# A change to a kernel

A Trainium2 kernel in raw Bass. Each change is traced through the code before it is run; then its result is given, and at the end why.

## The inputs

The reference program's inputs, by name, type and shape:

~~~text
x: float32 [6250, 128]
src: int32 [106250]
dst: int32 [106250]
edge_type_4: int32 [106250]
edge_weight: float32 [106250]
L0_gnn_W: float32 [128, 128]
L0_gnn_b: float32 [128]
L1_gnn_W1: float32 [4, 256, 128]
L1_gnn_b1: float32 [4, 128]
L1_gnn_W2: float32 [4, 128, 128]
L1_gnn_b2: float32 [4, 128]
L1_gnn_W_ih: float32 [384, 128]
L1_gnn_W_hh: float32 [384, 128]
L1_gnn_b_ih: float32 [384]
L1_gnn_b_hh: float32 [384]
~~~

## The kernel

This version passes the check below. Parts that the changes do not touch are left out, as marked.

~~~python
from contextlib import ExitStack
import numpy as np
import concourse.bass as bass
from concourse import mybir
from concourse.alu_op_type import AluOpType as ALU
F32 = mybir.dt.float32
BF16 = mybir.dt.bfloat16
I32 = mybir.dt.int32
ACT = mybir.ActivationFunctionType
AX = mybir.AxisListType.X
P = 128
WIN = 32
GT = 4
PR = 2
GP = GT // PR
NG = 4
UT = GT * NG
CW = 125
LAG = 3
FAR = 1.0e6
EPS = 1e-5
MAGIC = 12582912.0
def gnn_program(nc, x, src, dst, etype, eweight, W0, b0, W1, b1, W2, b2, Wih, Whh, bih, bhh, out):
    N, D = x.shape
    E = src.shape[0]
    T = W1.shape[0]
    KEYS = WIN * T
    NCH = N // CW
    NTILE = -(-E // P)
    NB = -(-NTILE // UT)
    NT = NB * UT
    NBLK = 4
    PB = NT // PR // NBLK
    NCOL = NT + UT
    NW = -(-N // WIN)
    NPAD = NW * WIN
    LASTB = NPAD - WIN
    NPC = 5
    PCH = NCH // NPC
    assert NBLK * PB * PR == NT and PB <= P
    assert D == P and KEYS == P and NCH * CW == N and CW <= P and NCH % NPC == 0
    h0_tab = nc.dram_tensor("h0_tab", [N, D], F32).ap()
    p_tab = nc.dram_tensor("p_tab", [N, T * D], F32).ap()
# ... lines 44 to 49 left out
    with ExitStack() as ctx:
        def sb(name, shape, dt=F32):
# ... lines 52 to 54 left out
        xs = sb("xs", [P, NCH, D])
        accs = sb("accs", [P, NPAD * T])
        acc0 = accs[:, 0:NPAD]
        cnt = accs[0:T + 1, NPAD:2 * NPAD]
        A0 = 2 * NPAD
# ... lines 60 to 62 left out
        ECOL = NBLK * PR * P
        assert A0 + 10 * ECOL <= NPAD * T
        dst_i, src_i, typ_i = tmp(0, I32), tmp(1, I32), tmp(2, I32)
        w_a, src_a, typ_a, rel_a, key_a, src4_a, cap_a = (tmp(n) for n in range(3, 10))
        edge0 = sb("edge0", [P, 3 * NT])
        rel_t, typ_t, w_t = (edge0[:, k * NT:(k + 1) * NT] for k in range(3))
        key_t = sb("key_t", [P, NT])
# ... lines 70 to 72 left out
        base_f = sb("base_f", [PB, NBLK])
        base_i = sb("base_i", [PB, NBLK + 1], I32)
        oct_f = sb("oct_f", [PB, 4])
# ... lines 76 to 80 left out
        badp = sb("badp", [P, 2])
# ... lines 82 to 85 left out
        nought = sb("nought", [P, 1])
        flag_i = sb("flag_i", [1, 1], I32)
        ident = sb("ident", [P, P])
        ones = sb("ones", [P, P])
        iota = sb("iota", [P, KEYS])
# ... lines 91 to 106 left out
        hot = sb("hot", [P, NG, GT, KEYS])
        hotT = sb("hotT", [P, 2, GT * P])
# ... lines 109 to 117 left out
        st = sb("st", [P, 3, T * D])
# ... lines 119 to 121 left out
        x1s = st[0:CW, 0, 2 * P:3 * P]
        w_raw = qwin[:, :, :, :].rearrange("p a b d -> p (a b) d")[:, 0:7, :]
        zrows = rows[:, 0, :, :].rearrange("p t d -> p (t d)")
        xstats = rows[0:CW, 1, :, :].rearrange("p t d -> p (t d)")[:, 0:NCH * 6].rearrange("p (c k) -> p c k", k=6)
# ... lines 126 to 133 stand in the diff
        R0, R1 = 10, 12
        FW = D + T + 1
        NOCT = NT // (NBLK * PR)
        GO = NGRP // NOCT
        sums0 = accs[0:CW, 0:(NCH + 1) * FW].rearrange("p (c f) -> p c f", f=FW)
        F0 = (NCH + 1) * FW
        assert NOCT == PB and F0 + R0 * GT * FW <= A0
        from_t = nodehot[0:CW, :, :, :].rearrange("p a b n -> p (a b n)")[:, 0:NOCT]
        next_t = nodehot[0:CW, :, :, :].rearrange("p a b n -> p (a b n)")[:, NOCT:2 * NOCT]
        def slot0(k):
            return accs[:, F0 + k * GT * FW:F0 + (k + 1) * GT * FW].rearrange("p (t f) -> p t f", f=FW)
# ... lines 145 to 153 left out
        stf = st[:, :, :].rearrange("p a b -> p (a b)")
        gru = stf[:, 0:5 * CW].rearrange("p (a b) -> p a b", a=5)
        o_st = stf[:, 2 * T * D:2 * T * D + D]
        pb = [ctx.enter_context(nc.psum_tensor(f"bank{i}", [P, 512], F32)) for i in range(8)]
# ... lines 158 to 170 stand in the diff
        s_g0 = [sem(f"s_gather0_{q}") for q in range(R0)]
        s_g1 = [sem(f"s_gather1_{q}") for q in range(R1)]
        s_ld = [sem(f"s_ld{q}") for q in range(2)]
        s_q = [sem(f"s_qwin{q}") for q in range(NG)]
        class Steps:
# ... lines 176 to 183 left out
            def done(self, ins):
                ins.then_inc(self.sem, 1)
# ... lines 186 to 199 left out
        def bcast(ap, n):
            return ap.unsqueeze(2).to_broadcast([ap.shape[0], ap.shape[1], n])
        def mid(ap, n):
            return ap.unsqueeze(1).to_broadcast([ap.shape[0], n, ap.shape[1]])
        def load_edges(eng, ap, to, pads, ev):
            flat = to.rearrange("p g e -> p (g e)")
            eng.dma_start(flat[0:LR, :], ap[0:LR * OCT].rearrange("(p e) -> p e", e=OCT)).then_inc(s[ev], 16)
            eng.wait_ge(s["pads"], pads)
# ... lines 208 to 221 stand in the diff
                           (w2, W2.rearrange("t f g -> f t g"))):
                eng.dma_start(to[:, :, :], ap).then_inc(s["w12_in"], 16)
            eng.dma_start(b2s[:, :], b2).then_inc(s["w12_in"], 16)
            eng.wait_ge(s["prep"], 5)
            with nc.allow_non_contiguous_dma(reason="one column of 104 numbers"):
                eng.dma_start(base_tab[0:NT // PR].rearrange("(p g) -> p g", p=PB), base_i[:, 0:NBLK]).then_inc(s["baseout"], 16)
                eng.dma_start(base_tab[NT // PR:].rearrange("(p a) -> p a", a=1), base_i[:, NBLK:]).then_inc(s["baseout"], 16)
# ... lines 229 to 231 left out
            eng.dma_start(q_tab[N:NPAD, :], zrows[0:NPAD - N, :]).then_inc(s["st_q"], 16)
            for k in ("st_c", "st_h", "st_p", "upd_st"):
                eng.sem_inc(s[k], 16)
        def act_prologue(eng):
# ... lines 236 to 246 left out
            eng.activation(tiny[:, 1:2], tiny[:, 0:1], ACT.Sqrt)
        def act_weights(eng):
            eng.wait_ge(s["wT"], 1)
            eng.activation(w0t[:, :], pb[0][:, 0:D], ACT.Copy)
            eng.activation(wih[:, :, :].rearrange("p k d -> p (k d)"), pb[0][:, D:4 * D], ACT.Copy)
            eng.activation(whh[:, :, :].rearrange("p k d -> p (k d)"), pb[1][:, 0:3 * D], ACT.Copy)
# ... lines 253 to 267 stand in the diff
                    ins = eng.activation(
                        to[:, 0:NT].rearrange("e (p k) -> e k p", k=2 * HK)[:, k * HK:(k + 1) * HK, :],
                        pb[b + k][:, 0:half].rearrange("e (k p) -> e k p", k=HK), ACT.Copy)
                ins.then_inc(s["preC"], 1)
        def act_wrap(eng, to, copied):
            eng.wait_ge(s["preC"], copied)
            eng.activation(to[:, NT:], to[:, 0:UT], ACT.Copy).then_inc(s["wrap"], 1)
        def pe_prologue(eng):
            eng.wait_ge(s["const"], 3)
            eng.wait_ge(s["scan"], 1)
            eng.matmul(pb[4][:, 0:1], ones[0:PB, :], badp[0:PB, 0:1], start=True, stop=True).then_inc(s["flagsum"], 1)
            eng.wait_ge(s["oct"], 1)
            eng.matmul(pb[5][:, 0:PB], ones[0:PB, :], oct_d[:, :], start=True, stop=True).then_inc(s["rows_out"], 1)
# ... lines 281 to 288 left out
        def pe_edges(eng):
            eng.wait_ge(s["prep"], 1)
            for n, (a, k, v) in enumerate(((src_a, "floats", 1), (typ_a, "floats", 2), (rel_a, "rel_in", 1),
                                           (w_a, "w_in", EDGES_IN), (src4_a, "keys_in", 1), (key_a, "keys_in", 2))):
                eng.wait_ge(s[k], v)
                if n == 0:
# ... lines 295 to 301 stand in the diff
                                        a[:, k // PR, k % PR * P:(k % PR + 1) * P], ident[0:PB, 0:PB])
                ins.then_inc(s["preT"], 1)
        def pool_prologue(eng):
# ... lines 305 to 307 left out
            eng.affine_select(out=ident[:, :], in_=ones[:, :], compare_op=ALU.is_equal, fill=0.0, base=0,
# ... lines 309 to 317 left out
        def pool_edges(eng):
            eng.memset(accs[:, 0:F0], 0.0).then_inc(s["sums_zero"], 1)
        in_order = [0]
        def seq(eng, ins):
            in_order[0] += 1
            ins.then_inc(s["step"], 1)
            eng.wait_ge(s["step"], in_order[0])
# ... lines 325 to 329 left out
        def dve_scan(eng):
# ... lines 331 to 348 left out
            eng.tensor_reduce(badp[0:PB, 0:1], bad[:, :, :], mybir.AxisListType.XY, ALU.max).then_inc(s["scan"], 1)
        def dve_octets(eng):
            seq(eng, eng.tensor_scalar(oct_f[:, 2:3], oct_f[:, 1:2], float(CW), None, ALU.mult))
            seq(eng, eng.tensor_tensor(oct_f[:, 3:4], oct_f[:, 0:1], oct_f[:, 2:3], ALU.subtract))
            eng.tensor_scalar(oct_d[:, :], ident[0:PB, 0:PB], oct_f[:, 3:4], None, ALU.mult).then_inc(s["oct"], 1)
        def dve_flag(eng):
            eng.wait_ge(s["flagsum"], 1)
            seq(eng, eng.tensor_scalar(badp[:, 0:1], pb[4][:, 0:1], 0.5, None, ALU.is_gt))
            eng.tensor_copy(flag_i[:, :], badp[0:1, 0:1]).then_inc(s["prep"], 1)
            eng.tensor_scalar(badp[:, 1:2], badp[:, 0:1], -1.0, 1.0, ALU.mult, ALU.add).then_inc(s["prep"], 1)
            eng.wait_ge(s["prep"], 2)
            eng.tensor_scalar(base_f[:, :], base_f[:, :], badp[0:PB, 1:2], None, ALU.mult).then_inc(s["prep"], 1)
            seq(eng, eng.tensor_scalar(oct_f[:, 1:3], oct_f[:, 1:3], badp[0:PB, 1:2], None, ALU.mult))
# ... lines 362 to 383 stand in the diff
            var, sq, r = mv[0:CW, 1:2], sd[0:CW, :], rs[0:CW, :]
            apart(eng)
            S.done(eng.bn_stats(stats[0:CW, 0, :], src_rows))
# ... lines 387 to 396 left out
            S.done(eng.reciprocal(r, sq))
            S.wait(eng, "half", c)
            S.done(eng.tensor_scalar(r, r, 2.0, None, ALU.mult))
            S.wait(eng, "rstd", c)
            S.done(eng.tensor_scalar(to, src_rows, mv[0:CW, 0:1], r, ALU.subtract, ALU.mult))
# ... lines 402 to 459 stand in the diff
                    step(j, n, q, w, NG - q if last else NG)
            with eng.Fori(0, NW) as w:
# ... lines 462 to 483 left out
        def pairs_in(eng, key, g, back=0, p=0):
            eng.wait_ge(s[key], g.pair + (RING * GP - back * GP + p))
        def bases(eng, pair, many, top=LASTB):
# ... lines 487 to 497 left out
        def l0_pool(eng):
# ... lines 499 to 506 left out
            eng.wait_ge(s["sums_zero"], 1)
            eng.memset(accs[:, 0:A0], 0.0).then_inc(s["zero"], 1)
            def step(j, n, q, w, left):
# ... lines 510 to 512 left out
                for t in range(GT):
                    k = g.slot * GT + t
                    eng.indirect_dma_start(G[:, g.slot, t, :], None, h0_tab,
                                           bass.IndirectOffsetOnAxis(rowno[:, 0, k:k + 1], 0)).then_inc(s_g0[g.slot], 16)
            layer(eng, step, lambda c, pairs, k: None, sweep_end=sweep_end)
        def l0_dve(eng):
# ... lines 519 to 524 stand in the diff
            def hots(g):
                cols = bass.ds(g.col, GT)
                eng.wait_ge(*grp("out0", g, NG))
                eng.tensor_tensor(typew[:, g.slot, :, 0:T], mid(iota[:, 0:T], GT), bcast(typ_t[:, cols], T), ALU.is_equal)
                eng.tensor_copy(typew[:, g.slot, :, T:T + 1], w_t[:, cols].unsqueeze(2))
                eng.tensor_tensor(nodehot[:, g.slot], mid(iota[:, 0:WIN], GT), bcast(rel_t[:, cols], WIN),
                                  ALU.is_equal).then_inc(s["dv0"], 1)
                eng.wait_ge(s["dv0"], g.gi + 1)
                eng.tensor_tensor(nodew[:, g.slot], nodehot[:, g.slot], bcast(w_t[:, cols], WIN),
                                  ALU.mult).then_inc(s["hot0"], 1)
            AHEAD = 2
            def step(j, n, q, w, left):
# ... lines 537 to 539 left out
                eng.wait_ge(*grp("out0", g))
# ... lines 541 to 548 left out
                    eng.tensor_tensor(a, o[0:T + 1, 256 + p * WIN:256 + (p + 1) * WIN], a, ALU.add).then_inc(s["acc0"], 1)
# ... lines 550 to 571 left out
        def l0_act(eng):
# ... lines 573 to 576 left out
            def chunk(c, pairs, k):
                cols = bass.ds(c * CW, CW)
# ... lines 579 to 600 left out
        def l0_pe(eng):
            eng.sem_inc(s["out0"], RING)
# ... lines 603 to 606 left out
            def step(j, n, q, w, left):
# ... lines 608 to 616 left out
                for t in range(GT):
                    p = t // PR
                    ins = eng.matmul(o[0:T + 1, 256 + p * WIN:256 + (p + 1) * WIN], typew[:, g.slot, t, :],
# ... lines 620 to 659 left out
        ALL_STORED = 16 + 16 * NCH
# ... lines 661 to 766 left out
            eng.sem_inc(s["tc1"], RING)
# ... lines 768 to 802 left out
        def l1_pe(eng):
# ... lines 804 to 810 left out
            def turn(g):
                eng.wait_ge(*grp("hot1", g))
                eng.wait_ge(*grp("tc1", g, 2))
                for t in range(GT):
                    ins = eng.transpose(pb[g.two][:, t * P:(t + 1) * P], hot[:, g.slot, t, :], ident[:, :])
                ins.then_inc(s["tr1"], 1)
            def expand(g):
# ... lines 818 to 820 left out
                for t in range(GT):
                    ins = eng.matmul(pb[2 + g.two][:, t * D:(t + 1) * D], hotT[:, g.two, t * P:(t + 1) * P],
                                     qwin[:, g.slot, t // PR, :], start=True, stop=True)
                ins.then_inc(s["exp1"], 1)
            def sums(g):
                eng.wait_ge(*grp("relu1", g))
                pairs_in(eng, "acc1", g, back=1)
                for t in range(GT):
                    p = t // PR
                    ins = eng.matmul(pb[4 + g.two][:, p * KEYS:(p + 1) * KEYS], rows[:, g.two, t, :], hot[:, g.slot, t, :],
# ... lines 831 to 870 left out
        def chunk_at(g, after):
            c, r = divmod(g - after, NG)
            c -= LAG
            return c if r == 0 and 0 <= c < NCH else None
        STEPS0 = NGRP + 8
        STEPS1 = NGRP + 6
        def f0_pool(eng):
            h0_stored(eng)
            eng.wait_ge(s["preT"], 6)
            eng.wait_ge(s["preC"], 1)
            for g in range(NGRP):
                if g >= R0:
                    eng.wait_ge(s["out0"], g - R0 + 1)
                for t in range(GT):
                    k = g * GT + t
                    eng.indirect_dma_start(slot0(g % R0)[:, t, 0:D], None, h0_tab,
                                           bass.IndirectOffsetOnAxis(src_t[:, k:k + 1], 0)).then_inc(s_g0[g % R0], 16)
        def f0_dve(eng):
# ... lines 889 to 912 stand in the diff
                eng.wait_ge(s["c_x1"], c + 1)
                seq(eng, eng.bn_stats(stats[0:CW, 0, :], xc))
                seq(eng, eng.bn_aggr(mv[0:CW, :], stats[0:CW, 0, :]))
                eng.tensor_scalar(var, var, EPS, None, ALU.add).then_inc(s["c_var"], 1)
            def normalize(c):
                xc, var, sq, r = xs[0:CW, c, :], mv[0:CW, 1:2], sd[0:CW, :], rs[0:CW, :]
                eng.wait_ge(s["c_var"], c + 1)
                eng.wait_ge(s["c_sqrt"], c + 1)
                seq(eng, eng.reciprocal(r, sq))
                seq(eng, eng.scalar_tensor_tensor(sq, r, var, sq, ALU.mult, ALU.add))
                seq(eng, eng.reciprocal(r, sq))
                if c:
                    eng.wait_ge(s["c_hT"], c)
                eng.tensor_scalar(st[0:CW, 0, P:2 * P], xc, mv[0:CW, 0:1], r, ALU.subtract, ALU.mult).then_inc(s["c_nrm"], 1)
            def q_out(c):
                eng.wait_ge(s["c_q"], c + 1)
                eng.wait_ge(s["st_q"], c * 16 + 16)
                eng.tensor_tensor(st[0:CW, 2, :], pb[5][0:CW, :], b1r[0:CW, :], ALU.add).then_inc(s["c_qe"], 1)
            def gather_sums(o, b):
# ... lines 932 to 938 stand in the diff
                ins.then_inc(s["acc0"], 1)
            hots(0)
            hots(1)
# ... lines 942 to 964 stand in the diff
                    eng.wait_ge(s["c_w0"], c)
                eng.wait_ge(s["st_c"], c * 16 + 16)
                eng.activation(st[:, 0, 0:CW], pb[6][:, 0:CW], ACT.Copy)
                eng.activation(g_cnt[0:T, :], pb[6][0:T, 128:128 + CW], ACT.Copy).then_inc(s["c_agg"], 1)
            def root(c):
                eng.wait_ge(s["c_var"], c + 1)
                eng.activation(sd[0:CW, :], mv[0:CW, 1:2], ACT.Sqrt).then_inc(s["c_sqrt"], 1)
            def hidden(c):
                eng.wait_ge(s["c_hT"], c + 1)
                if c:
                    eng.wait_ge(s["c_q"], c)
                eng.wait_ge(s["st_h"], c * 16 + 16)
                eng.activation(h1s, pb[4][:, 0:CW], ACT.Relu, scale=2.0).then_inc(s["c_h1"], 1)
            def p_out(c):
                eng.wait_ge(s["c_p"], c + 1)
                eng.wait_ge(s["st_p"], c * 16 + 16)
# ... lines 981 to 988 stand in the diff
                    root(c)
                if (c := chunk_at(g, 4)) is not None:
                    hidden(c)
                if (c := chunk_at(g, 5)) is not None:
                    p_out(c)
                    clear(c)
                if NGRP - R0 < g <= NGRP:
                    eng.wait_ge(s["out0"], g)
                    eng.activation(slot0((g - 1) % R0), nought[:, :].to_broadcast([P, GT * FW]).rearrange("p (t f) -> p t f", f=FW),
                                   ACT.Copy).then_inc(s["zeroed"], 1)
            eng.wait_ge(s["acc0"], NOCT)
            rest = sums0[:, NCH, :]
            eng.activation(rest, nought[0:CW, :].to_broadcast([CW, FW]), ACT.Copy).then_inc(s["zeroed"], 1)
            gap = accs[:, F0 + R0 * GT * FW:A0]
            eng.activation(gap, nought[:, :].to_broadcast([P, A0 - F0 - R0 * GT * FW]), ACT.Copy).then_inc(s["zeroed"], 1)
        def f0_pe(eng):
            eng.wait_ge(s["preC"], 6)
            eng.wait_ge(s["sets"], 1)
            eng.wait_ge(s["w12_in"], W12_IN)
            def group(g):
# ... lines 1009 to 1019 stand in the diff
                eng.wait_ge(s["acc0"], ready(c) // GO)
                if c:
                    eng.wait_ge(s["c_agg"], c)
                eng.transpose(pb[6][:, 0:CW], sums0[:, c, 0:D], ident[0:CW, 0:CW])
                eng.transpose(pb[6][0:T, 128:128 + CW], sums0[:, c, D:D + T], ident[0:CW, 0:CW]).then_inc(s["c_turn"], 1)
            def w0(c):
                eng.wait_ge(s["c_agg"], c + 1)
                if c:
                    eng.wait_ge(s["c_x1"], c)
                eng.matmul(pb[6][0:CW, 256:256 + D], st[:, 0, 0:CW], w0t[:, :], start=True, stop=True).then_inc(s["c_w0"], 1)
            def turned(c):
                eng.wait_ge(s["c_nrm"], c + 1)
                if c:
                    eng.wait_ge(s["c_h1"], c)
                eng.transpose(pb[4][:, 0:CW], st[0:CW, 0, P:2 * P], ident[0:CW, 0:CW]).then_inc(s["c_hT"], 1)
            def p_rows_of(c):
                eng.wait_ge(s["c_h1"], c + 1)
# ... lines 1037 to 1046 left out
            for g in range(STEPS0):
# ... lines 1048 to 1057 left out
                if (c := chunk_at(g, 5)) is not None:
                    p_rows_of(c)
        def f0_sp(eng):
            for c in range(NCH):
                eng.wait_ge(s["c_agg"], c + 1)
                eng.dma_start(c_tab[c * T:(c + 1) * T, :], g_cnt[0:T, :]).then_inc(s["st_c"], 16)
# ... lines 1064 to 1076 stand in the diff
                for t in range(GT):
                    k = g * GT + t
                    eng.indirect_dma_start(slot1(g % R1)[:, t, :], None, p_rows,
# ... lines 1080 to 1086 stand in the diff
                for p in range(GP):
                    b = base[g % 2 * GP + p]
                    eng.dma_start(qwin[:, g % NG, p, :], q_rows[bass.ds(b * T, KEYS), :]).then_inc(s_q[g % NG], 16)
# ... lines 1090 to 1097 left out
            for g in range(-2, STEPS1):
# ... lines 1099 to 1104 left out
                if (c := chunk_at(g, 5)) is not None:
                    finished(c)
            eng.wait_ge(s["upd_st"], 16 * NCH + 16)
        def f1_dve(eng):
            h0_stored(eng)
# ... lines 1110 to 1116 stand in the diff
                eng.wait_ge(s_g1[g % R1], 16 * GT * (g // R1 + 1))
                if g >= 2:
                    eng.wait_ge(s["out1"], g - 1)
                eng.tensor_tensor(rows[:, g % 2], pb[2 + g % 2][:, :].rearrange("p (t d) -> p t d", d=D), slot1(g % R1),
                                  ALU.add).then_inc(s["sum1"], 1)
            d, n_, z, r = gru[:, 4, :], gru[:, 3, :], gru[:, 2, :], gru[:, 1, :]
            def candidate(c):
# ... lines 1124 to 1127 left out
                eng.tensor_tensor(d, pb[7][:, 0:CW], d, ALU.add).then_inc(s["u_pre"], 1)
            def blend(c):
# ... lines 1130 to 1132 left out
                eng.tensor_tensor(d, d, n_, ALU.add).then_inc(s["u_new"], 1)
            def add_x(c):
                eng.wait_ge(s["u_out"], c + 1)
                eng.wait_ge(s["upd_st"], c * 16 + 16)
                eng.tensor_tensor(o_st[0:CW, :], pb[7][0:CW, 256:256 + D], xs[0:CW, c, :], ALU.add).then_inc(s["u_add"], 1)
            for g in range(-3, STEPS1):
# ... lines 1139 to 1142 left out
                if (c := chunk_at(g, 4)) is not None:
                    add_x(c)
                if (c := chunk_at(g, 2)) is not None:
                    candidate(c)
                if (c := chunk_at(g, 3)) is not None:
# ... lines 1148 to 1154 stand in the diff
                    eng.wait_ge(s["out1"], g + 1)
                    for p in range(GP):
                        if g or p:
                            eng.wait_ge(s["acc1"], g * GP + p)
                        a = accs[:, bass.ds(base[g % NG * GP + p] * T, KEYS)]
                        eng.tensor_tensor(a, pb[4 + g % 2][:, p * KEYS:(p + 1) * KEYS], a, ALU.add).then_inc(s["acc1"], 1)
        def f1_act(eng):
            eng.activation(tiny[:, 1:2], tiny[:, 0:1], ACT.Sigmoid)
            def hot_copy(g):
# ... lines 1164 to 1170 stand in the diff
            def agg_copy(c):
                eng.wait_ge(s["u_agg"], c + 1)
                if c:
                    eng.wait_ge(s["u_gate"], c)
                eng.activation(gru[:, 0, :], pb[6][:, 0:CW], ACT.Copy).then_inc(s["u_aggc"], 1)
# ... lines 1176 to 1186 left out
            for g in range(-2, STEPS1):
# ... lines 1188 to 1195 left out
                if (c := chunk_at(g, 2)) is not None:
                    tanh(c)
        def f1_pe(eng):
            eng.wait_ge(s["acc0"], NOCT)
            for k in ("c_x1", "c_h1", "c_pe", "c_qe"):
# ... lines 1201 to 1210 stand in the diff
                eng.wait_ge(s_q[g % NG], 16 * GP * (g // NG + 1))
                if g >= 2:
                    eng.wait_ge(s["sum1"], g - 1)
                for t in range(GT):
                    ins = eng.matmul(pb[2 + g % 2][:, t * D:(t + 1) * D], hotT[:, g % 2, t * P:(t + 1) * P],
                                     qwin[:, g % NG, t // PR, :], start=True, stop=True)
                ins.then_inc(s["exp1"], 1)
            def sums(g):
# ... lines 1219 to 1221 left out
                for t in range(GT):
                    p = t // PR
                    ins = eng.matmul(pb[4 + g % 2][:, p * KEYS:(p + 1) * KEYS], rows[:, g % 2, t, :], hot[:, g % NG, t, :],
                                     start=t % PR == 0, stop=t % PR == PR - 1)
                ins.then_inc(s["out1"], 1)
# ... lines 1227 to 1272 left out
        block = ctx.enter_context(nc.Block())
        @block.sync
# ... lines 1275 to 1293 stand in the diff
        def _(eng):
            pe_prologue(eng)
# ... lines 1296 to 1298 left out
        def _(eng):
            dve_pads(eng)
            dve_scan(eng)
# ... lines 1302 to 1317 stand in the diff
def kernel(**inputs):
    import concourse.bacc as bacc
# ... lines 1320 to 1330 left out
~~~

## The check

Each version is built for the chip and then run in the instruction-level simulator with its race detector on. The run must end, and the outputs must be finite and agree with the reference within bounds. A version can fail by a data race, a semaphore race, a deadlock, NaN or inf, wrong values, a read of memory that it has not written, or a refusal by the build. The simulator fills memory that was never written with NaN and refuses most reads of bytes that still belong to an earlier tile.

## Change 1, to the kernel above

~~~diff
--- before.py
+++ after.py
@@ -126,8 +126,13 @@
         shift0, var0, sd0, rs0 = (rows[0:CW, 1, :, :].rearrange("p t d -> p (t d)")[:, (6 + i) * NCH:(7 + i) * NCH]
                                   for i in range(4))
         h0s = [hot[0:CW, :, :, :].rearrange("p a b k -> p (a b k)"), G[0:CW, :, :, :].rearrange("p a b k -> p (a b k)"),
-               st[0:CW, :, :].rearrange("p a b -> p (a b)"), accs[0:CW, A0 + 10 * ECOL:]]
-        h0s = [a[:, 0:PCH * D].rearrange("p (c d) -> p c d", d=D) for a in h0s + h0s[0:1]]
+               st[0:CW, :, :].rearrange("p a b -> p (a b)"), accs[0:CW, A0 + 10 * ECOL:],
+               accs[0:CW, (NCH + 1) * (D + T + 1):]]
+        h0s = [a[:, 0:PCH * D].rearrange("p (c d) -> p c d", d=D) for a in h0s]
+        x_lin = x.rearrange("(p c) d -> p c d", p=CW)
+        h0_lin = h0_tab.rearrange("(p c) d -> p c d", p=CW)
+        x_mod = x.rearrange("(c p) d -> p c d", p=CW)
+        HALVES = (slice(0, 112), slice(112, CW))
         cntb = sb("cntb", [T + 1, 2, CW])
         g_cnt = cntb[:, 0, :]
         NGRP = NT // GT
@@ -158,13 +163,13 @@
         s = {n: sem("s_" + n) for n in (
             "dst_in src_in typ_in w_in wload w12_in pads const qpad zero wT sets "
             "step scan flagsum oct rows_out masks prep baseout basein "
-            "floats rel_in keys_in preT preC wrap "
-            "stats0 sqrt0 norm0_a norm0_d zeroed "
+            "rel_go pstep floats rel_in keys_in preT preC wrap x_again "
+            "stats0 sqrt0 norm0_a norm0_d norm0_p zeroed "
             "idx0 dv0 hot0 out0 acc0 "
             "idx1 hot1 tr1 tc1 exp1 sum1 relu1 out1 acc1 "
             "swept0 swept1 shift "
             "mid_d mid_a mid_p st_c st_h st_p st_q upd_d upd_a upd_p upd_ld upd_st "
-            "sums_zero c_turn c_wsum c_agg c_w0 c_x1 c_var c_sqrt c_nrm c_hT c_h1 c_p c_pe c_q c_qe c_zero "
+            "sums_zero iota_set c_turn c_wsum c_agg c_w0 c_x1 c_var c_sqrt c_nrm c_hT c_h1 c_p c_pe c_q c_qe c_zero "
             "u_agg u_aggc u_gate u_rz u_pre u_tanh u_new u_out u_add").split()}
         s_x = [sem(f"s_x{i}") for i in range(NPC)]
         s_h0 = [sem(f"s_h0_{i}") for i in range(NPC)]
@@ -208,14 +213,19 @@
             eng.dma_start(flat[LR:n_full, :], ap[LR * OCT:n_full * OCT].rearrange("(p e) -> p e", e=OCT)).then_inc(s[ev], 16)
             eng.dma_start(flat[n_full:PB, 0:n_tail], ap[E - n_tail:E].rearrange("(a e) -> a e", a=1)).then_inc(s[ev], 16)
         EDGES_IN = 3 * 16
+        EDGE_BANK = (4, 6, 4, 6, 4, 6)
+        iota_p = pb[1][:, 0:P]
+        SUM_BANK = (0, 2, 3)
         WLOADS = 8 * 16
         W12_IN = 4 * 16
         def sp_prologue(eng):
             load_edges(eng, dst, dst_i, 1, "dst_in")
             for i in range(NPC):
-                eng.dma_start(xs[0:CW, i * PCH:(i + 1) * PCH, :],
-                              x[i * PCH * CW:(i + 1) * PCH * CW, :].rearrange("(c p) d -> p c d", p=CW)).then_inc(s_x[i], 16)
-            load_edges(eng, src, src_i, 2, "src_in")
+                if i == 1:
+                    load_edges(eng, src, src_i, 2, "src_in")
+                cols = slice(i * PCH, (i + 1) * PCH)
+                for h in HALVES:
+                    eng.dma_start(xs[h, cols, :], x_lin[h, cols, :]).then_inc(s_x[i], 16)
             load_edges(eng, etype, typ_i, 3, "typ_in")
             load_edges(eng, eweight, w_a, 4, "w_in")
             for to, ap in ((w1a, W1[:, 0:D, :].rearrange("t f g -> f t g")), (w1b, W1[:, D:2 * D, :].rearrange("t f g -> f t g")),
@@ -253,15 +263,18 @@
             eng.activation(bg[:, :], pb[1][:, 384:390], ACT.Copy)
             eng.activation(b0bc[:, :], pb[2][:, 0:D], ACT.Copy)
             eng.activation(b1r[:, :], pb[3][:, :], ACT.Copy).then_inc(s["sets"], 1)
-        def act_floats(eng):
-            for k, a, a_i in (("src_in", src_a, src_i), ("typ_in", typ_a, typ_i)):
-                eng.wait_ge(s[k], EDGES_IN)
-                eng.activation(a, a_i, ACT.Copy).then_inc(s["floats"], 1)
+        def act_float(eng, k, a, a_i):
+            eng.wait_ge(s[k], EDGES_IN)
+            eng.activation(a, a_i, ACT.Copy).then_inc(s["floats"], 1)
+        def act_root(eng, b):
+            cols = slice(BATCH[b][0] * PCH, BATCH[b][1] * PCH)
+            eng.wait_ge(s["stats0"], 3 * b + 1)
+            eng.activation(sd0[:, cols], var0[:, cols], ACT.Sqrt).then_inc(s["sqrt0"], 1)
         def act_edges(eng, arrays):
             for n in arrays:
                 to = (src_t, typ_t, rel_t, w_t, src4_t, key_t)[n]
                 eng.wait_ge(s["preT"], n + 1)
-                b = 4 + 2 * (n % 2)
+                b = EDGE_BANK[n]
                 half = NT // 2
                 HK = NBLK * PR // 2
                 for k in range(2):
@@ -295,7 +308,7 @@
                     eng.wait_ge(s["masks"], 1)
                 if n >= 2:
                     eng.wait_ge(s["preC"], n - 1)
-                b = 4 + 2 * (n % 2)
+                b = EDGE_BANK[n]
                 for k in range(NBLK * PR):
                     c = k * PB % (NT // 2)
                     ins = eng.transpose(pb[b + 2 * k // (NBLK * PR)][:, c:c + PB],
@@ -362,22 +375,33 @@
             eng.tensor_copy(base_i[:, NBLK:NBLK + 1], oct_f[:, 1:2]).then_inc(s["prep"], 1)
             eng.wait_ge(s["prep"], 3)
             eng.tensor_copy(base_i[:, 0:NBLK], base_f[:, :]).then_inc(s["prep"], 1)
-            seq(eng, eng.tensor_scalar(oct_f[:, 3:4], badp[0:PB, 1:2], float(CW), None, ALU.mult))
+            eng.tensor_scalar(oct_f[:, 3:4], badp[0:PB, 1:2], float(CW), None, ALU.mult).then_inc(s["rel_go"], 1)
         def dve_masks(eng):
             eng.wait_ge(s["rows_out"], 1)
             eng.tensor_scalar(from_t, pb[5][0:CW, 0:PB], part[0:CW, :], None, ALU.is_le)
             eng.tensor_scalar(next_t, pb[5][0:CW, 0:PB], part[0:CW, :], None, ALU.is_gt).then_inc(s["masks"], 1)
-        def dve_rel(eng):
+        pool_order = [0]
+        def pool_seq(eng, ins):
+            pool_order[0] += 1
+            ins.then_inc(s["pstep"], 1)
+            eng.wait_ge(s["pstep"], pool_order[0])
+        def pool_rel(eng):
+            eng.wait_ge(s["rel_go"], 1)
             dst_o, rel_o, key_o = (a.rearrange("p g e -> p (g e)") for a in (dst_i, rel_a, key_a))
-            seq(eng, eng.tensor_scalar(rel_o, dst_o, oct_f[:, 2:3], None, ALU.subtract))
-            seq(eng, eng.tensor_scalar(key_o, rel_o, float(CW) - 0.5, oct_f[:, 3:4], ALU.is_gt, ALU.mult))
+            pool_seq(eng, eng.tensor_scalar(rel_o, dst_o, oct_f[:, 2:3], None, ALU.subtract))
+            pool_seq(eng, eng.tensor_scalar(key_o, rel_o, float(CW) - 0.5, oct_f[:, 3:4], ALU.is_gt, ALU.mult))
             eng.tensor_tensor(rel_o, rel_o, key_o, ALU.subtract).then_inc(s["rel_in"], 1)
-        def dve_keys(eng):
+        def pool_keys(eng):
+            pool_seq(eng, eng.tensor_scalar(cap_a, dst_i, 1.0, None, ALU.mult))
+            pool_seq(eng, eng.tensor_tensor(cap_a, cap_a, bcast(base_f[:, :], PR * P), ALU.subtract))
             eng.wait_ge(s["rel_in"], 1)
+            pool_seq(eng, eng.tensor_scalar(cap_a, cap_a, float(T), None, ALU.mult))
+            eng.wait_ge(s["floats"], 1)
+            pool_seq(eng, eng.tensor_scalar(src4_a, src_a, float(T), None, ALU.mult))
             eng.wait_ge(s["floats"], 2)
-            eng.scalar_tensor_tensor(src4_a, src_a, float(T), typ_a, ALU.mult, ALU.add).then_inc(s["keys_in"], 1)
-            seq(eng, eng.tensor_tensor(cap_a, dst_i, bcast(base_f[:, :], PR * P), ALU.subtract))
-            eng.scalar_tensor_tensor(key_a, cap_a, float(T), typ_a, ALU.mult, ALU.add).then_inc(s["keys_in"], 1)
+            eng.tensor_tensor(src4_a, src4_a, typ_a, ALU.add).then_inc(s["keys_in"], 1)
+            eng.tensor_tensor(key_a, cap_a, typ_a, ALU.add).then_inc(s["keys_in"], 1)
+        def dve_gate_bias(eng):
             eng.wait_ge(s["sets"], 1)
             eng.tensor_tensor(brz[:, :], bg[:, 0:2], bg[:, 3:5], ALU.add)
         def ln_dve(eng, S, A, c, src_rows, to):
@@ -402,58 +426,78 @@
         def ln_act(eng, S, D_, c):
             D_.wait(eng, "eps", c)
             S.done(eng.activation(sd[0:CW, :], mv[0:CW, 1:2], ACT.Sqrt))
-        def dve_stats(eng):
-            for c in range(NCH):
-                if c % PCH == 0:
-                    eng.wait_ge(s_x[c // PCH], 16)
-                ins = eng.bn_stats(xstats[:, c, :], xs[0:CW, c, :])
+        BATCH = ((0, 2), (2, 4), (4, 5))
+        BY_ACT, BY_DVE = 5, 8
+        def dve_stats(eng, b):
+            for i in range(*BATCH[b]):
+                eng.wait_ge(s_x[i], 32)
+                for c in range(i * PCH, (i + 1) * PCH):
+                    ins = eng.bn_stats(xstats[:, c, :], xs[0:CW, c, :])
             seq(eng, ins)
-            mean_e, m2_e, mean_o, m2_o = (xstats[:, :, i] for i in (1, 2, 4, 5))
-            eng.tensor_tensor(shift0, mean_e, mean_o, ALU.add)
-            eng.tensor_tensor(var0, m2_e, m2_o, ALU.add)
-            seq(eng, eng.tensor_tensor(rs0, mean_e, mean_o, ALU.subtract))
-            seq(eng, eng.scalar_tensor_tensor(rs0, rs0, 0.25, rs0, ALU.mult, ALU.mult))
-            seq(eng, eng.scalar_tensor_tensor(var0, var0, 1.0 / D, rs0, ALU.mult, ALU.add))
-            eng.tensor_scalar(var0, var0, EPS, None, ALU.add).then_inc(s["stats0"], 1)
-            eng.wait_ge(s["sqrt0"], 1)
-            seq(eng, eng.reciprocal(rs0, sd0))
-            seq(eng, eng.tensor_tensor(rs0, rs0, var0, ALU.mult))
-            seq(eng, eng.tensor_tensor(sd0, rs0, sd0, ALU.add))
-            seq(eng, eng.reciprocal(rs0, sd0))
-            eng.scalar_tensor_tensor(shift0, shift0, -1.0, rs0, ALU.mult, ALU.mult).then_inc(s["stats0"], 1)
-            eng.tensor_scalar(sd0, rs0, 2.0, None, ALU.mult).then_inc(s["stats0"], 1)
-        BY_ACT = 5
-        def act_normalize(eng):
-            eng.wait_ge(s["stats0"], 3)
-            for i in range(NPC):
-                if i == NPC - 1:
-                    eng.wait_ge(s_h0[0], 16)
+        def dve_variance(eng, b):
+            cols = slice(BATCH[b][0] * PCH, BATCH[b][1] * PCH)
+            sh, va, r = shift0[:, cols], var0[:, cols], rs0[:, cols]
+            mean_e, m2_e, mean_o, m2_o = (xstats[:, cols, i] for i in (1, 2, 4, 5))
+            eng.tensor_tensor(sh, mean_e, mean_o, ALU.add)
+            eng.tensor_tensor(va, m2_e, m2_o, ALU.add)
+            seq(eng, eng.tensor_tensor(r, mean_e, mean_o, ALU.subtract))
+            seq(eng, eng.scalar_tensor_tensor(r, r, 0.25, r, ALU.mult, ALU.mult))
+            seq(eng, eng.scalar_tensor_tensor(va, va, 1.0 / D, r, ALU.mult, ALU.add))
+            eng.tensor_scalar(va, va, EPS, None, ALU.add).then_inc(s["stats0"], 1)
+        def dve_scales(eng, b):
+            cols = slice(BATCH[b][0] * PCH, BATCH[b][1] * PCH)
+            sh, va, r, q = shift0[:, cols], var0[:, cols], rs0[:, cols], sd0[:, cols]
+            eng.wait_ge(s["sqrt0"], b + 1)
+            seq(eng, eng.reciprocal(r, q))
+            seq(eng, eng.tensor_tensor(r, r, va, ALU.mult))
+            seq(eng, eng.tensor_tensor(q, r, q, ALU.add))
+            seq(eng, eng.reciprocal(r, q))
+            eng.scalar_tensor_tensor(sh, sh, -1.0, r, ALU.mult, ALU.mult).then_inc(s["stats0"], 1)
+            eng.tensor_scalar(q, r, 2.0, None, ALU.mult).then_inc(s["stats0"], 1)
+        def act_normalize(eng, b):
+            eng.wait_ge(s["stats0"], 3 * b + 3)
+            for i in range(*BATCH[b]):
                 for k in range(BY_ACT):
                     c = i * PCH + k
                     ins = eng.activation(h0s[i][:, k, :], xs[0:CW, c, :], ACT.Relu, bias=shift0[:, c:c + 1],
                                          scale=sd0[:, c:c + 1])
                 ins.then_inc(s["norm0_a"], 1)
-        def dve_normalize(eng):
-            eng.wait_ge(s["stats0"], 3)
-            for i in range(NPC):
-                if i == NPC - 1:
-                    eng.wait_ge(s_h0[0], 16)
-                for k in range(BY_ACT, PCH):
+        def dve_normalize(eng, b):
+            eng.wait_ge(s["stats0"], 3 * b + 3)
+            for i in range(*BATCH[b]):
+                for k in range(BY_ACT, BY_DVE):
                     c = i * PCH + k
                     ins = eng.tensor_scalar(h0s[i][:, k, :], xs[0:CW, c, :], sd0[:, c:c + 1], shift0[:, c:c + 1],
                                             ALU.mult, ALU.add)
                 seq(eng, ins)
-                rest = h0s[i][:, BY_ACT:, :]
+                rest = h0s[i][:, BY_ACT:BY_DVE, :]
                 eng.tensor_scalar(rest, rest, 0.0, None, ALU.max).then_inc(s["norm0_d"], 1)
+        def pool_normalize(eng, b):
+            eng.wait_ge(s["stats0"], 3 * b + 3)
+            for i in range(*BATCH[b]):
+                for k in range(BY_DVE, PCH):
+                    c = i * PCH + k
+                    ins = eng.tensor_scalar(h0s[i][:, k, :], xs[0:CW, c, :], sd0[:, c:c + 1], shift0[:, c:c + 1],
+                                            ALU.mult, ALU.add)
+                pool_seq(eng, ins)
+                rest = h0s[i][:, BY_DVE:, :]
+                eng.tensor_scalar(rest, rest, 0.0, None, ALU.max).then_inc(s["norm0_p"], 1)
         def h0_stored(eng):
             for k in s_h0:
-                eng.wait_ge(k, 16)
+                eng.wait_ge(k, 32)
         def sp_store_h0(eng):
             for i in range(NPC):
                 eng.wait_ge(s["norm0_a"], i + 1)
                 eng.wait_ge(s["norm0_d"], i + 1)
-                eng.dma_start(h0_tab[i * PCH * CW:(i + 1) * PCH * CW, :].rearrange("(c p) d -> p c d", p=CW),
-                              h0s[i]).then_inc(s_h0[i], 16)
+                eng.wait_ge(s["norm0_p"], i + 1)
+                for h in HALVES:
+                    eng.dma_start(h0_lin[h, i * PCH:(i + 1) * PCH, :], h0s[i][h]).then_inc(s_h0[i], 16)
+        def sp_x_again(eng):
+            for i in range(NPC):
+                cols = slice(i * PCH, (i + 1) * PCH)
+                for h in HALVES:
+                    eng.dma_start(xs[h, cols, :], x_mod[h, cols, :]).then_inc(s["x_again"], 16)
+        X_AGAIN = 2 * NPC * 16
         def layer(eng, step, chunk, sweep_start=None, sweep_end=None):
             def body(j, n, w, last=False):
                 for q in range(NG):
@@ -519,6 +563,7 @@
             eng.sem_inc(s["hot0"], RING)
             eng.sem_inc(s["acc0"], RING * GP)
             MD.start(eng)
+            eng.wait_ge(s["x_again"], X_AGAIN)
             eng.wait_ge(s["wrap"], 1)
             first_rownos(eng, 0, src_t, "idx0")
             eng.wait_ge(s["zero"], 1)
@@ -889,24 +934,23 @@
             h0_stored(eng)
             eng.wait_ge(s["preC"], 4)
             eng.wait_ge(s["sums_zero"], 1)
+            eng.wait_ge(s["sets"], 1)
+            eng.tensor_copy(iota_p, iota[:, :]).then_inc(s["iota_set"], 1)
+            eng.wait_ge(s["iota_set"], 1)
             def hots(g):
+                cols, G0 = slice(g * GT, (g + 1) * GT), slot0(g % R0)
                 if g >= NG:
                     eng.wait_ge(s["out0"], g - NG + 1)
-                eng.tensor_tensor(hot[:, g % NG, :, 0:CW], mid(iota[:, 0:CW], GT),
-                                  bcast(rel_t[:, g * GT:(g + 1) * GT], CW), ALU.is_equal).then_inc(s["hot0"], 1)
-            def weigh(g):
-                cols, G0 = slice(g * GT, (g + 1) * GT), slot0(g % R0)
-                if g >= R0:
-                    eng.wait_ge(s["out0"], g - R0 + 1)
                 eng.tensor_tensor(G0[:, :, D:D + T], mid(iota[:, 0:T], GT), bcast(typ_t[:, cols], T), ALU.is_equal)
                 eng.tensor_copy(G0[:, :, D + T:FW], w_t[:, cols].unsqueeze(2))
-                eng.wait_ge(s_g0[g % R0], 16 * GT * (g // R0 + 1))
-                eng.tensor_tensor(G0[:, :, 0:D], G0[:, :, 0:D], bcast(w_t[:, cols], D), ALU.mult).then_inc(s["dv0"], 1)
+                eng.tensor_tensor(hot[:, g % NG, :, 0:CW], mid(iota_p[:, 0:CW], GT), bcast(rel_t[:, cols], CW),
+                                  ALU.is_equal).then_inc(s["hot0"], 1)
             def residual(c):
                 xc, var = xs[0:CW, c, :], mv[0:CW, 1:2]
                 eng.wait_ge(s["acc0"], ready(c) // GO)
                 if c == 0:
                     eng.wait_ge(s["sets"], 1)
+                    eng.wait_ge(s["x_again"], X_AGAIN)
                 seq(eng, eng.scalar_tensor_tensor(xc, b0bc[0:CW, :], sums0[:, c, FW - 1:FW], xc, ALU.mult, ALU.add))
                 eng.wait_ge(s["c_w0"], c + 1)
                 eng.tensor_tensor(xc, pb[6][0:CW, 256:256 + D], xc, ALU.add).then_inc(s["c_x1"], 1)
@@ -932,7 +976,7 @@
                 eng.wait_ge(s["out0"], (o + 1) * GO)
                 if o:
                     eng.wait_ge(s["acc0"], o)
-                got = pb[o % 4][0:CW, 0:FW]
+                got = pb[SUM_BANK[o % 3]][0:CW, 0:FW]
                 for n, m in ((0, from_t), (1, next_t)):
                     a = sums0[:, bass.ds(b + n, 1), :].rearrange("p a f -> p (a f)")
                     ins = eng.scalar_tensor_tensor(a, got, m[:, o:o + 1], a, ALU.mult, ALU.add)
@@ -942,23 +986,28 @@
             for g in range(STEPS0):
                 if g + 2 < NGRP:
                     hots(g + 2)
-                if g < NGRP:
-                    weigh(g)
-                if (c := chunk_at(g, 7)) is not None:
-                    q_out(c)
-                if (c := chunk_at(g, 3)) is not None:
-                    residual(c)
-                if (c := chunk_at(g, 4)) is not None:
-                    normalize(c)
                 o = (g - GO) // GO
                 if (g - GO) % GO == 0 and 0 <= o < NOCT:
                     if o % 4 == 0:
                         first = bases(eng, NT // PR + o, 4, NCH - 1)
                     gather_sums(o, first[o % 4])
+                if (c := chunk_at(g, 3)) is not None:
+                    residual(c)
+                if (c := chunk_at(g, 4)) is not None:
+                    normalize(c)
+                if (c := chunk_at(g, 7)) is not None:
+                    q_out(c)
         def f0_act(eng):
             h0_stored(eng)
             eng.wait_ge(s["preT"], 6)
-            eng.activation(accs[:, A0:], nought[:, :].to_broadcast([P, NPAD * T - A0]), ACT.Copy).then_inc(s["zeroed"], 1)
+            eng.wait_ge(s["preC"], 4)
+            ZW = -(-(NPAD * T - A0) // NCH)
+            def weigh(g):
+                G0 = slot0(g % R0)
+                eng.wait_ge(s_g0[g % R0], 16 * GT * (g // R0 + 1))
+                for t in range(GT):
+                    ins = eng.activation(G0[:, t, 0:D], G0[:, t, 0:D], ACT.Copy, scale=w_t[:, g * GT + t:g * GT + t + 1])
+                ins.then_inc(s["dv0"], 1)
             def sums(c):
                 eng.wait_ge(s["c_turn"], c + 1)
                 if c:
@@ -981,8 +1030,12 @@
                 eng.activation(st[0:CW, 1, :], pb[7][0:CW, :], ACT.Copy).then_inc(s["c_pe"], 1)
             def clear(c):
                 eng.wait_ge(s["c_x1"], c + 1)
+                part_c = accs[:, A0 + c * ZW:min(A0 + (c + 1) * ZW, NPAD * T)]
+                eng.activation(part_c, nought[:, :].to_broadcast([P, part_c.shape[1]]), ACT.Copy)
                 eng.activation(sums0[:, c, :], nought[0:CW, :].to_broadcast([CW, FW]), ACT.Copy).then_inc(s["c_zero"], 1)
             for g in range(STEPS0):
+                if g < NGRP:
+                    weigh(g)
                 if (c := chunk_at(g, 1)) is not None:
                     sums(c)
                 if (c := chunk_at(g, 3)) is not None:
@@ -1009,11 +1062,11 @@
                 eng.wait_ge(s["hot0"], g + 1)
                 eng.wait_ge(s["dv0"], g + 1)
                 o = g // GO
-                if g % GO == 0 and o >= 4:
-                    eng.wait_ge(s["acc0"], o - 3)
+                if g % GO == 0 and o >= 3:
+                    eng.wait_ge(s["acc0"], o - 2)
                 for t in range(GT):
                     n = g % GO * GT + t
-                    ins = eng.matmul(pb[o % 4][0:CW, 0:FW], hot[:, g % NG, t, 0:CW], slot0(g % R0)[:, t, :],
+                    ins = eng.matmul(pb[SUM_BANK[o % 3]][0:CW, 0:FW], hot[:, g % NG, t, 0:CW], slot0(g % R0)[:, t, :],
                                      start=n == 0, stop=n == GO * GT - 1)
                 ins.then_inc(s["out0"], 1)
             def turned_sums(c):
@@ -1064,13 +1117,14 @@
                 eng.wait_ge(s["c_h1"], c + 1)
                 eng.dma_start(h_tab[c * P:(c + 1) * P, :], h1s).then_inc(s["st_h"], 16)
                 eng.wait_ge(s["c_pe"], c + 1)
-                eng.dma_start(p_tab[c * CW:(c + 1) * CW, :], st[0:CW, 1, :]).then_inc(s["st_p"], 16)
+                for h in (HALVES if c == NCH - 1 else (slice(0, CW),)):
+                    eng.dma_start(p_tab[c * CW + h.start:c * CW + h.stop, :], st[h, 1, :]).then_inc(s["st_p"], 16)
                 eng.wait_ge(s["c_qe"], c + 1)
                 eng.dma_start(q_tab[c * CW:(c + 1) * CW, :], st[0:CW, 2, :]).then_inc(s["st_q"], 16)
         def f1_pool(eng):
             eng.wait_ge(s["out0"], NGRP)
             eng.wait_ge(s["preC"], 5)
-            eng.wait_ge(s["st_p"], ALL_STORED)
+            eng.wait_ge(s["st_p"], ALL_STORED + 16)
             for g in range(NGRP):
                 if g >= R1:
                     eng.wait_ge(s["sum1"], g - R1 + 1)
@@ -1080,7 +1134,7 @@
                                            bass.IndirectOffsetOnAxis(src4_t[:, k:k + 1], 0)).then_inc(s_g1[g % R1], 16)
         def f1_sp(eng):
             for k in ("st_p", "st_q", "st_h", "st_c"):
-                eng.wait_ge(s[k], ALL_STORED)
+                eng.wait_ge(s[k], ALL_STORED + (16 if k == "st_p" else 0))
             def windows(g, base):
                 if g >= NG:
                     eng.wait_ge(s["exp1"], g - NG + 1)
@@ -1110,7 +1164,7 @@
             def hots(g):
                 if g >= NG:
                     eng.wait_ge(s["out1"], g - NG + 1)
-                eng.tensor_tensor(hot[:, g % NG], mid(iota[:, :], GT), bcast(key_t[:, g * GT:(g + 1) * GT], KEYS),
+                eng.tensor_tensor(hot[:, g % NG], mid(iota_p, GT), bcast(key_t[:, g * GT:(g + 1) * GT], KEYS),
                                   ALU.is_equal).then_inc(s["hot1"], 1)
             def total(g):
                 eng.wait_ge(s["exp1"], g + 1)
@@ -1148,7 +1202,7 @@
                     blend(c)
                 if 0 <= g < NGRP:
                     if g == 0:
-                        eng.wait_ge(s["zeroed"], 1 + R0 + 2)
+                        eng.wait_ge(s["zeroed"], R0 + 2)
                         eng.wait_ge(s["c_zero"], NCH)
                     if g % NG == 0:
                         base = bases(eng, g * GP, NG * GP)
@@ -1164,7 +1218,7 @@
                 eng.wait_ge(s["tr1"], g + 1)
                 if g >= 2:
                     eng.wait_ge(s["exp1"], g - 1)
-                eng.activation(hotT[:, g % 2, :], pb[g % 2][:, :], ACT.Copy).then_inc(s["tc1"], 1)
+                eng.activation(hotT[:, g % 2, :], pb[0][:, :], ACT.Copy).then_inc(s["tc1"], 1)
             def relu(g):
                 eng.wait_ge(s["sum1"], g + 1)
                 eng.activation(rows[:, g % 2], rows[:, g % 2], ACT.Relu).then_inc(s["relu1"], 1)
@@ -1201,10 +1255,10 @@
                 eng.wait_ge(s[k], NCH)
             def turn(g):
                 eng.wait_ge(s["hot1"], g + 1)
-                if g >= 2:
-                    eng.wait_ge(s["tc1"], g - 1)
+                if g >= 1:
+                    eng.wait_ge(s["tc1"], g)
                 for t in range(GT):
-                    ins = eng.transpose(pb[g % 2][:, t * P:(t + 1) * P], hot[:, g % NG, t, :], ident[:, :])
+                    ins = eng.transpose(pb[0][:, t * P:(t + 1) * P], hot[:, g % NG, t, :], ident[:, :])
                 ins.then_inc(s["tr1"], 1)
             def expand(g):
                 eng.wait_ge(s["tc1"], g + 1)
@@ -1275,19 +1329,23 @@
         def _(eng):
             sp_prologue(eng)
             sp_store_h0(eng)
+            sp_x_again(eng)
             choose(eng, [l0_sp, l1_sp], [f0_sp, f1_sp])
         @block.scalar
         def _(eng):
             act_prologue(eng)
-            act_floats(eng)
+            act_float(eng, "src_in", src_a, src_i)
             act_weights(eng)
+            act_root(eng, 0)
             act_edges(eng, range(1))
-            eng.wait_ge(s["stats0"], 1)
-            eng.activation(sd0, var0, ACT.Sqrt).then_inc(s["sqrt0"], 1)
-            act_edges(eng, range(1, 4))
+            act_normalize(eng, 0)
+            act_root(eng, 1)
+            act_float(eng, "typ_in", typ_a, typ_i)
+            act_normalize(eng, 1)
+            act_root(eng, 2)
+            act_normalize(eng, 2)
+            act_edges(eng, range(1, 6))
             act_wrap(eng, src_t, 1)
-            act_normalize(eng)
-            act_edges(eng, range(4, 6))
             act_wrap(eng, src4_t, 5)
             choose(eng, [l0_act, l1_act], [f0_act, f1_act])
         @block.tensor
@@ -1302,16 +1360,30 @@
             dve_octets(eng)
             dve_flag(eng)
             dve_masks(eng)
-            dve_rel(eng)
-            dve_stats(eng)
-            dve_normalize(eng)
-            dve_keys(eng)
+            dve_stats(eng, 0)
+            dve_variance(eng, 0)
+            dve_stats(eng, 1)
+            dve_scales(eng, 0)
+            dve_normalize(eng, 0)
+            dve_variance(eng, 1)
+            dve_stats(eng, 2)
+            dve_scales(eng, 1)
+            dve_normalize(eng, 1)
+            dve_variance(eng, 2)
+            dve_scales(eng, 2)
+            dve_normalize(eng, 2)
+            dve_gate_bias(eng)
             eng.wait_ge(s["basein"], 16)
             choose(eng, [l0_dve, l1_dve], [f0_dve, f1_dve])
         @block.gpsimd
         def _(eng):
             pool_prologue(eng)
             pool_edges(eng)
+            pool_rel(eng)
+            pool_normalize(eng, 0)
+            pool_keys(eng)
+            pool_normalize(eng, 1)
+            pool_normalize(eng, 2)
             choose(eng, [l0_pool, l1_pool], [f0_pool, f1_pool])
 _INS = ["x", "src", "dst", "edge_type_4", "edge_weight", "L0_gnn_W", "L0_gnn_b", "L1_gnn_W1", "L1_gnn_b1", "L1_gnn_W2",
         "L1_gnn_b2", "L1_gnn_W_ih", "L1_gnn_W_hh", "L1_gnn_b_ih", "L1_gnn_b_hh"]
~~~

### Trace

1. The hunks in order.
 - h0s: a fifth buffer in `accs`; `x_lin`, `h0_lin`, `x_mod`, `HALVES`.
 - Semaphores: adds `rel_go pstep x_again norm0_p iota_set`.
 - Loads: x in two DMAs per piece; `src` after piece 0; constants `EDGE_BANK`, `iota_p` (bank 1), `SUM_BANK`.
 - ACT: `act_float`, `act_root`, same edge banks.
 - rel and keys move to Pool; LayerNorm becomes three batches over ACT, DVE and Pool; xs is reloaded.
 - l0_dve: waits `x_again`.
 - f0_dve: iota to PSUM, `weigh` moves to ACT, step order changes, three sum banks.
 - f0_act: zeroing of `accs[:, A0:]` split into `clear`.
 - f0_sp, f1: the last `p_tab` store is split; `zeroed` count; one turn bank.
 - Engine programs reordered.

2. Sizes. T = 4 from KEYS = 128. "One column of 104 numbers" suggests PB = 104, so NT = 832, NGRP = 208, NOCT = 104, GO = 2. `chunk_at(207+8, 7)` gives c = 52-3 = 49, consistent with NCH = 50, PCH = 10, N = 6250. Then NPAD = 6272, A0 = 12544, FW = 133, F0 = 51*133 = 6783. These are inferred but fit: xstats plus four arrays need 10*50 = 500 columns of 512.

3. Fifth buffer: `accs[0:CW, (NCH + 1) * (D + T + 1):]` begins at F0 and takes 1280 columns, to 8063, below A0. The Pool memset of `accs[:, 0:F0]` stops where it starts. It overlaps gather slots 0 to 2. Could f0 overwrite it before its store ends? f0_pool and f0_dve both begin with `h0_stored(eng)`, now waiting 32 on each `s_h0`. For l0, `eng.memset(accs[:, 0:A0], 0.0)` also covers it; whether `h0_stored` precedes that is in lines 499 to 506, left out.

4. Split DMAs. Each `s_x[i]` receives 2*16, and `dve_stats` waits 32; each `s_h0[i]` likewise. Partial counts never matter, because every printed wait is for the full total. `x_lin` places node p*NCH+c at partition p; `h0_lin` writes the same mapping back, and normalization is per row, so h0_tab keeps node order.

5. Later code wants xs in the (c p) layout. Does the reload overwrite values still needed? `sp_store_h0` waits `norm0_a`, `norm0_d`, `norm0_p` up to 5 before `sp_x_again`, so all three engines' reads are finished. First use in f0 is `residual(0)`, after `eng.wait_ge(s["x_again"], X_AGAIN)`: 10 DMAs, 160. l0_dve waits too. `add_x` is later on DVE.

6. Batches. `stats0` on DVE goes variance 0: 1; scales 0: 2, 3; variance 1: 4; scales 1: 5, 6; variance 2: 7; scales 2: 8, 9. ACT roots wait 1, 4, 7; normalizers wait 3, 6, 9. Does scales read `sh` and `va` too early? `sh` precedes three `seq` calls; `va` is covered by `sqrt0`, which ACT raises only after `stats0`. BY_ACT 5, BY_DVE 8 and PCH 10 leave 5, 3 and 2 chunks, none empty.

7. Prologue deadlock? ACT: float src, weights, root 0, edge 0, normalize 0, root 1, float typ, normalize 1, root 2, normalize 2, edges 1 to 5. DVE needs from ACT only `sqrt0` 1, 2, 3, then `sets`. Edge 0 needs `preT` 1, from `floats` 1 and masks. Pool's `floats` 2 needs ACT past root 1, which needs `stats0` 4 from DVE; Pool is not in that chain. PE's typ transpose waits `floats` 2, and its n = 2 waits `preC` 1, already issued. No cycle closes.

8. Pool arithmetic. `rel_go` is raised after `base_f` and `oct_f[:, 1:3]`, both waited on DVE; `dst_i` was scanned by DVE before. `pool_seq` separates each dependent pair. key_a serves as scratch in `pool_rel`; its final write follows `wait_ge(s["rel_in"], 1)`. Operands are SBUF only, as Pool requires. Each op stays within its own partitions, so the Trainium skill's GPSIMD warning on cross-core reads does not apply. (dst-base)*T+typ equals the former result. `keys_in` gets 1 at src4 and 2 at key, in Pool order.

9. `iota_p`. ACT's last reads of bank 1 (`whh`, `bg`) precede `sets`; DVE waits `sets` before the copy and `iota_set` after it. Does anything write bank 1 later? Sums use 0, 2, 3; f1 `turn` uses `pb[0]`; expand 2, 3; sums 4, 5; the printed chunk work 4 to 7. Each DVE compare that reads `iota_p` has one PSUM input, within the limit that the Trainium skill's PSUM page gives.

10. Sum banks. Octet o uses `SUM_BANK[o % 3]` and waits `acc0` >= o-2. At o = 3 it needs 1, which `gather_sums(0)` raises; at o = 103 it needs 101, raised by `gather_sums(100)`. Correct reuse distance.

11. Slots. `hots(g)` writes columns D:FW of slot g%10 after `out0` >= g-3, stricter than the old g-9. The `hot0` wait covers those DVE writes; `dv0` now covers ACT's columns 0:D, after `s_g0`. w_t has been written under `preC` 4. A [P,1] scale pointer is an ordinary ACTIVATE operand. PE waits both semaphores.

12. Does the new step order stall? At g = 16, DVE runs hots(18) (`out0` >= 15), gather_sums(7) (`out0` >= 16, group 15), then normalize(0). ACT weighs g at the head of its step, so group 15 waits on no chunk work of step 16. Gather 7 comes before residual(1) at step 19. `q_out(c-1)` now follows `residual(c)`. SP needs `c_qe` c only before storing c_tab[c]; residual(c) needs `st_c` through c-1, hence q_out(c-2), one round earlier. PE's exact chunk order is left out, but the printed offsets give no cycle.

13. Clearing. ZW = ceil(12544/50) = 251; chunk 49 covers 12299 to 12544, 245 columns. PE's last reads there precede `preT` 6, which f0_act waits for, and the Pool inputs are ordered through `keys_in`. `zeroed` is now 10 slots + rest + gap = 12 = R0+2; `c_zero` covers the parts. Both are waited at f1_dve g = 0.

14. The last p_tab store is two DMAs, giving 16 extra; f1_pool and f1_sp wait `ALL_STORED + 16`. `p_out(49)` needs only 800, the initial 16 plus 49 stores, before either half.

15. f1 turn: single bank 0, `tc1` >= g before turn(g), so copy g-1 is done. Does copy g-1 need a later turn? It waits `tr1` g and `exp1` g-2; expand(g-3) uses an older hotT. The loop order in lines 1227 to 1272 is left out; the printed waits point backwards. Bank 0's old sums are finished by `acc0` NOCT.

16. Weighing. No printed line yields a fault. The riskiest new access is the xs reload under a changed layout, closed by the three norm waits and `X_AGAIN`. What remains is the l0 memset over the fifth buffer, possible only if the unseen lines lack a store wait, and f0/f1 loop orders not shown. The forecast is a pass.

Verdict before the run: it passes the check (chance of passing: 77 in 100).

### Result

The version passed the check. It also gave the right result on a Trainium2 chip.

## Why change 1 passed

A near version failed with a data race:

~~~text
PsumBankConflict: PSUM bank conflict (core 0): PE WRITE(bank6) and the earlier DVE READ(bank6) both use PSUM bank 6, partitions 0-31, and nothing orders them: the earlier instruction is DVE instruction #205 and engine PE is only synchronized with DVE instructions through #199.
Prior Instruction I-17538 : DVE TensorTensor out=[dt.float32@hot_set:[[2048, 128], [128, 4], [1, 125]]] in=[dt.float32@bank6_set+384:[[512, 128], [0, 4], [1, 125]], dt.float32@edge0_set+64:[[2496, 128], [1, 4], [0, 125]]] op=AluOpType.is_equal  update:S[s_hot0]++1
[cut]
~~~

From that version to this one (the hunks that bear on the fault; 2 others are left out):

~~~diff
--- before.py
+++ after.py
@@ -214,6 +214,7 @@
             eng.dma_start(flat[n_full:PB, 0:n_tail], ap[E - n_tail:E].rearrange("(a e) -> a e", a=1)).then_inc(s[ev], 16)
         EDGES_IN = 3 * 16
-        EDGE_BANK = (4, 6, 4, 6, 4, 4)
-        iota_p = pb[6][:, 3 * P:4 * P]
+        EDGE_BANK = (4, 6, 4, 6, 4, 6)
+        iota_p = pb[1][:, 0:P]
+        SUM_BANK = (0, 2, 3)
         WLOADS = 8 * 16
         W12_IN = 4 * 16
@@ -934,4 +935,5 @@
             eng.wait_ge(s["preC"], 4)
             eng.wait_ge(s["sums_zero"], 1)
+            eng.wait_ge(s["sets"], 1)
             eng.tensor_copy(iota_p, iota[:, :]).then_inc(s["iota_set"], 1)
             eng.wait_ge(s["iota_set"], 1)
@@ -975,5 +977,5 @@
                 if o:
                     eng.wait_ge(s["acc0"], o)
-                got = pb[o % 4][0:CW, 0:FW]
+                got = pb[SUM_BANK[o % 3]][0:CW, 0:FW]
                 for n, m in ((0, from_t), (1, next_t)):
                     a = sums0[:, bass.ds(b + n, 1), :].rearrange("p a f -> p (a f)")
@@ -1061,9 +1063,9 @@
                 eng.wait_ge(s["dv0"], g + 1)
                 o = g // GO
-                if g % GO == 0 and o >= 4:
-                    eng.wait_ge(s["acc0"], o - 3)
+                if g % GO == 0 and o >= 3:
+                    eng.wait_ge(s["acc0"], o - 2)
                 for t in range(GT):
                     n = g % GO * GT + t
-                    ins = eng.matmul(pb[o % 4][0:CW, 0:FW], hot[:, g % NG, t, 0:CW], slot0(g % R0)[:, t, :],
+                    ins = eng.matmul(pb[SUM_BANK[o % 3]][0:CW, 0:FW], hot[:, g % NG, t, 0:CW], slot0(g % R0)[:, t, :],
                                      start=n == 0, stop=n == GO * GT - 1)
                 ins.then_inc(s["out0"], 1)
@@ -1217,5 +1219,5 @@
                 if g >= 2:
                     eng.wait_ge(s["exp1"], g - 1)
-                eng.activation(hotT[:, g % 2, :], pb[g % 2][:, :], ACT.Copy).then_inc(s["tc1"], 1)
+                eng.activation(hotT[:, g % 2, :], pb[0][:, :], ACT.Copy).then_inc(s["tc1"], 1)
             def relu(g):
                 eng.wait_ge(s["sum1"], g + 1)
@@ -1254,8 +1256,8 @@
             def turn(g):
                 eng.wait_ge(s["hot1"], g + 1)
-                if g >= 2:
-                    eng.wait_ge(s["tc1"], g - 1)
+                if g >= 1:
+                    eng.wait_ge(s["tc1"], g)
                 for t in range(GT):
-                    ins = eng.transpose(pb[g % 2][:, t * P:(t + 1) * P], hot[:, g % NG, t, :], ident[:, :])
+                    ins = eng.transpose(pb[0][:, t * P:(t + 1) * P], hot[:, g % NG, t, :], ident[:, :])
                 ins.then_inc(s["tr1"], 1)
             def expand(g):
~~~

The easiest place to break was the iota moved into PSUM. `hots(g)` in `f0_dve` reads it for every group, called two groups ahead of its loop step, so the bank that holds it must get no PE write while the loop runs unless that write is ordered against those reads.

`iota_p = pb[1][:, 0:P]` keeps it right, together with two freeings of bank 1. `SUM_BANK = (0, 2, 3)` takes the octet sums off it, with `acc0` at `o - 2` for reuse after three octets. `turn` and `hot_copy` use only `pb[0]`, with `tc1` at `g`. `eng.wait_ge(s["sets"], 1)` puts ACT's last printed reads of bank 1, `whh` and `bg`, before the copy.

In the near version iota sat in `pb[6][:, 3 * P:4 * P]`. The message names the DVE read `bank6_set+384`, the `is_equal` that raises `s_hot0`, against a PE write of bank 6. The PE instruction is cut; likely it is chunk work in `turned_sums` or `w0`. Those use columns below 384, so the bytes are disjoint. The rule, from the message and the PSUM page, is by bank and 32-partition quadrant, not by address. PE was synchronized only through DVE #199, while the read was #205.

The trace in hindsight. The forecast was right. Step 9 decided it: bank 1 has no printed writer in the fast path after the iota copy; step 10's reuse distance and step 15's single turn bank complete it. Step 16 ranked the xs reload as riskiest; the near run failed at the iota bank instead, which step 9 had closed. Step 2's sizes were inferred, but they recompute. Steps 3, 12 and 15 left points to unprinted lines. The pass settles 12 and 15 for the path that ran, f0 and f1: the near version's message shows an instruction of `f0_dve`, and the hunks do not touch the flag; l0 did not run, so step 3's l0 memset stays open.

To carry over. When a constant operand moves from SBUF into PSUM, list every later access to that whole bank by the other engines, reads included, not just of its columns, and check that each is moved away or ordered against every read.
